# A change to a kernel

A Trainium2 kernel in raw Bass. Each change is traced through the code before it is run; then its result is given, and at the end why.

## The inputs

From the reference program:

~~~python
kernel_name = 'mk_prb_d2_jaxref_r8_e541f4'
~~~

The reference program's inputs, by name, type and shape:

~~~text
L0_attn_x: float32 [8, 512, 128]
L0_attn_ln_gamma: float32 [128]
L0_attn_ln_beta: float32 [128]
L0_attn_w_qkv: float32 [128, 384]
L0_attn_b_qkv: float32 [384]
L0_attn_w_out: float32 [128, 128]
L0_attn_b_out: float32 [128]
L0_ffn_wq: float32 [128, 128]
L0_ffn_wk: float32 [128, 128]
L0_ffn_wv: float32 [128, 128]
L0_ffn_wp: float32 [128, 128]
L0_ffn_wo: float32 [128, 128]
L0_ffn_ln1_g: float32 [128]
L0_ffn_ln1_b: float32 [128]
L0_ffn_ln2_g: float32 [128]
L0_ffn_ln2_b: float32 [128]
L0_ffn_sel_w: float32 [128, 32]
L0_ffn_keys: float32 [32, 128, 128]
L0_ffn_values: float32 [32, 128, 128]
L1_attn_Wqk: float32 [128, 128]
L1_attn_bqk: float32 [128]
L1_attn_gamma: float32 [2, 128]
L1_attn_beta: float32 [2, 128]
L1_attn_Wv: float32 [128, 128]
L1_attn_bv: float32 [128]
L1_attn_rel_emb: float32 [32, 1]
L1_ffn_ln_w: float32 [128]
L1_ffn_ln_b: float32 [128]
L1_ffn_router_w: float32 [128, 8]
L1_ffn_gate_w: float32 [8, 128, 256]
L1_ffn_up_w: float32 [8, 128, 256]
L1_ffn_down_w: float32 [8, 256, 128]
L1_ffn_sh_gate: float32 [128, 256]
L1_ffn_sh_up: float32 [128, 256]
L1_ffn_sh_down: float32 [256, 128]
~~~

## The kernel

This version passes the check below. Parts that the changes do not touch are left out, as marked.

~~~python
from contextlib import ExitStack
import numpy as np
import concourse.bass as bass
from concourse import mybir
ALU = mybir.AluOpType
ACT = mybir.ActivationFunctionType
AX = mybir.AxisListType
F32 = mybir.dt.float32
F32R = mybir.dt.float32r
U32 = mybir.dt.uint32
I32 = mybir.dt.int32
PE_ENGINE = mybir.EngineType.PE
ACT_ENGINE = mybir.EngineType.Activation
POOL_ENGINE = mybir.EngineType.Pool
SP_ENGINE = mybir.EngineType.SP
P = 128
TT = 4
T = P * TT
HD = 8
HG = 4
NG = 4
E0, TOPK = 32, 4
E1 = 8
EPS = 1e-5
MAX_BUCKETS, MAX_DISTANCE = 32, 128
SHIFTS = 7
ERF_P = 0.3275911
FAR = 1e15
ERF_A = (0.254829592, -0.284496736, 1.421413741, -1.453152027, 1.061405429)
(S1, K1), (S2, K2) = [(-float(z.real), float(z.imag) ** 2) for z in np.roots(ERF_A[::-1]) if z.imag > 0]
TOKENS = 4096
ROUNDS = TOKENS // T
KIND = (0, 0, 1, 0, 1, 0, 1, 1) * (ROUNDS - 1) + (0, 0, 1, 0, 0, 1, 1, 1)
HEADS_OF = (0, 1, 0, 2, 1, 3, 2, 3) * (ROUNDS - 1) + (0, 1, 0, 2, 3, 1, 2, 3)
GROUPS = 2 * NG
NPROB = 12
LAST_REL, LAST_PLAIN = (5,) * (ROUNDS - 1) + (4,), 7
PV = (10, 10, 18, 18)
CAP = TOKENS + P
ROW1 = P + 4
TILES0 = TOKENS * TOPK // P + E0
TILES1 = TOKENS // P + E1
TABLES_PLACE = (16 + NPROB + 3 * HG + 3 + 8 + 1 + 4 + 1 + 2 + 1) * T + 2 * TT * 32
LAP_PLACE = 118 * P
SORT0, SORT1 = TILES0 // 4, TILES1 // 4
def attention_steps(rounds):
    slots = {}
    def put(slot, what, g, n=0):
        slots.setdefault(slot, []).append((what, g, n))
# ... lines 50 to 106 left out
LAYER1 = {
# ... lines 108 to 115 left out
            ("s2", 33.9), ("sq", 35.2), ("ex2", 36.5), ("o1", 44.4)),
    "POOL": tuple(("gather", at) for at in (-32.3, -31, -29.7, -28.4, -25.2, -23.9, -21.3, -18.7, -17.4, -14.8, -13.5,
                                            -12.3, -11, -9.7, -8.4, -7.1))
            + tuple(("scatter", at) for at in (26.7, 30.6, 33.1, 37)),
}
TABLES1 = {"PE": (28.6, 29.6, 31), "DVE": (28.8, 29.8, 31.2)}
def layer1_steps(engine, rounds):
    got = []
    for r in range(rounds):
        seen = {}
        for what, at in LAYER1[engine]:
            seen[what] = seen.get(what, -1) + 1
            got.append((PERIOD1 * r + at, (what, r, seen[what])))
        if r == rounds - 1:
            for n, at in enumerate(TABLES1.get(engine, ())):
                got.append((PERIOD1 * r + at, ("table", r, n)))
    return [step for at, step in sorted(got)]
def order_of(steps, names):
    return {step: i for i, step in enumerate(s for s in steps if s[0] in names)}
def build(nc, io, out):
    rounds = io["x"].shape[0]
    steps = attention_steps(rounds)
    order1 = {engine: layer1_steps(engine, rounds) for engine in LAYER1}
    MISC = order_of(steps, ("zT", "v", "shift", "heads", "onT", "out", "x2T", "sel", "rank", "table"))
    PAIR = order_of(steps, ("proj", "rep", "rot"))
    RING1 = order_of(steps, ("max",))
    RING2 = order_of(steps, ("prob",))
    NORM = order_of([s for s in steps if s[2] == 2], ("stats", "ln2_stats"))
    PROJ = order_of(steps, ("proj",))
# ... lines 145 to 147 left out
    xs0 = nc.dram_tensor("xs0", (CAP * E0 + P, P), F32, kind="Internal").ap()
    ys0 = nc.dram_tensor("ys0", (TILES0 * P, P), F32, kind="Internal").ap()
    xs1 = nc.dram_tensor("xs1", (CAP * E1 + P, ROW1), F32, kind="Internal").ap()
    ys1 = nc.dram_tensor("ys1", (TOKENS + TILES1 * P, P), F32, kind="Internal").ap()
    ctx = ExitStack()
    with ctx:
        base = (nc.sbuf_base + 63) // 64 * 64
        cursor = [base]
        def at(name, shape, dt, where):
            return nc.alloc_sbuf_tensor_at(name, shape, dt, offset=where)
        def size(shape):
            return (int(np.prod(shape[1:])) * 4 + 31) // 32 * 32
        def sb(name, shape, dt=F32):
            t = at(name, shape, dt, cursor[0])
            cursor[0] += size(shape)
            return t
        def region(*layouts):
            start, end = cursor[0], cursor[0]
            got = []
            for layout in layouts:
                here = start
                for name, shape, dt in layout:
                    got.append(at(name, shape, dt, here))
                    here += size(shape)
                end = max(end, here)
            cursor[0] = end
            return got
        ident = sb("ident", [P, P])
        strip = sb("strip", [P, NG, 9, 32], F32R)
        headmask = sb("headmask", [P, HG])
        iota = sb("iota", [P, E0])
        room = sb("room", [P, E0])
        tri = sb("tri", [P, P])
        below = sb("below", [P, P])
        ones = sb("ones", [P, P])
        zeros = sb("zeros", [P, ROW1])
        pos_hi = sb("pos_hi", [P, T], F32R)
        pos_lo = sb("pos_lo", [P, T], F32R)
        cos_t = sb("cos_t", [P, T])
# ... lines 187 to 196 left out
        acc_all = sb("acc_all", [P, rounds, TT, P])
# ... lines 198 to 207 left out
        tiles_i = sb("tiles_i", [P, TILES0], I32)
        tiles_f = sb("tiles_f", [P, TILES0])
        spare = sb("spare", [P, 1])
        ids_first = sb("ids_first", [P, TT, ROW1 - P], I32)
        pool_spare = sb("pool_spare", [P, 1])
        (u_hi, u_lo, probs, kmask, qrep, q_hi, q_lo, k_hi, k_lo, krep, negmax, rot_a, rot_b, o_sb, on_tm, out_tm,
         x_in, xn, z_tm, hT0, hT1, rden, src, x2_tm, xk, sg0, eqt, mask0, m8, i8, base0,
         _, pm_f, pos_f, wpart, colrows,
         keys, vals, gate_up, down_w, xinT, hT, key_t, y_tm, chosen, hop,
         _, ends, past, width, expert_i, place_i, tail_i, count, moved, _, zin,
         xn1, z1, xfT, xn1T, qkT, q1T, k1T, ls1, ls2, v1, o1, _, lz, la, lt, lp, sgn, sg, hm, xes, lg, m81, i81,
         mask1, base1, sc1, cvec, zin1, xinT1, sg1, hm1, hmT1, y1_tm, ends1, past1, width1, expert1_i,
         place1_i, tail1_i, count1, slots1, choice1, slot1f, tokens1, apart1, yg, biasl, w_l1, rows1,
         _, prep_t, prep_e, onehot, relc, shift, _, yk) = region(
            [("u_hi", [P, 2, HG, T], F32R), ("u_lo", [P, 2, HG, T], F32R),
             ("probs", [P, NPROB, T], F32), ("kmask", [P, 3 * HG, T], F32R), ("qrep", [P, 3, T], F32R),
             ("q_hi", [P, 2, T], F32R), ("q_lo", [P, 2, T], F32R), ("k_hi", [P, 2, T], F32R),
# ... lines 225 to 242 left out
            [("xn1", [P, 2, TT, P], F32), ("z1", [P, TT, P], F32), ("xfT", [P, T], F32), ("xn1T", [P, T], F32),
             ("qkT", [P, T], F32), ("q1T", [P, T], F32), ("k1T", [P, T], F32), ("ls1", [P, 10 * P], F32),
             ("ls2", [P, 10 * P], F32), ("v1", [P, 2, TT, P], F32), ("o1", [P, T], F32),
             ("weights_place", [P, (E1 + 1) * 6 * P], F32),
             ("lz", [P, 10 * P], F32), ("la", [P, 10 * P], F32), ("lt", [P, 10 * P], F32), ("lp", [P, 10 * P], F32),
             ("sgn", [P, 10 * P], F32), ("sg", [P, 2, T], F32), ("hm", [P, 2, T], F32),
             ("xes", [P, TT, ROW1], F32), ("lg", [P, TT, E1], F32), ("m81", [P, TT, 8], F32), ("i81", [P, TT, 8], U32),
             ("mask1", [P, TT, E1], F32), ("base1", [P, TT, E1], F32),
             ("sc1", [P, TT], F32), ("cvec", [P, 2, TT], F32),
             ("zin1", [P, 3, 4, ROW1], F32), ("xinT1", [P, 2, T], F32), ("sg1", [P, 4, 2 * P], F32),
             ("hm1", [P, 2, 4, 2 * P], F32), ("hmT1", [P, 2, 2 * T], F32), ("y1_tm", [P, 2, 4, P], F32),
             ("ends1", [E1, 32], F32), ("past1", [E1, TILES1], F32),
             ("width1", [E1, 32], F32), ("expert1_i", [1, TILES1], I32), ("place1_i", [1, TILES1], I32),
             ("tail1_i", [1, E1], I32),
             ("count1", [E1, 32], F32),
             ("slots1", [P, TT], I32), ("choice1", [P, TT], F32), ("slot1f", [P, TT], F32), ("tokens1", [P, TILES1], I32), ("apart1", [P, 4], F32),
             ("yg", [P, 2, TOPK, TT, P], F32), ("biasl", [P, T], F32), ("w_l1", [P, 2, P], F32), ("rows1", [P, 1, P], F32)],
            [("bias_place", [P, LAP_PLACE], F32), ("prep_t", [P, T + P], F32), ("prep_e", [P, T + P], F32),
             ("onehot", [MAX_BUCKETS, T + P], F32), ("relc", [MAX_BUCKETS, 1], F32), ("shift", [P, 2, SHIFTS], F32)],
            [("home_place", [P, LAP_PLACE], F32), ("yk", [P, rounds, TT, P], F32)])
        assert cursor[0] <= nc.sbuf_usable_end, (cursor[0], nc.sbuf_usable_end)
        def bank(name, shape):
            return ctx.enter_context(nc.psum_tensor(name, shape, F32))
        ring1 = bank("ring1", [P, 2, T])
        ring2 = bank("ring2", [P, 2, T])
        acc = bank("acc", [P, T])
        pair = bank("pair", [P, 2, T])
        misc = bank("misc", [P, T])
        def sem(name):
            return ctx.enter_context(nc.semaphore(name))
# ... lines 273 to 318 left out
        zeroed = sem("zeroed")
# ... lines 320 to 338 left out
        fin_free = sem("fin_free")
# ... lines 340 to 343 left out
        rows1_ready = sem("rows1_ready")
# ... lines 345 to 349 left out
        lap_used = sem("lap_used")
        s1_ready = sem("s1_ready")
        s2_ready = sem("s2_ready")
        scattered1 = sem("scattered1")
        gates_full = sem("gates_full")
        gates_free = sem("gates_free")
        ups_full = sem("ups_full")
# ... lines 357 to 360 left out
        erf_ready = sem("erf_ready")
        down_full = sem("down_full")
        o1_ready = sem("o1_ready")
        zin1_full = [sem(f"zin1_full{i}") for i in range(3)]
        y1_stored = [sem(f"y1_stored{i}") for i in range(2)]
        xinT1_full = sem("xinT1_full")
        xinT1_ready = sem("xinT1_ready")
# ... lines 368 to 371 left out
        hmT1_ready = [sem(f"hmT1_ready{a}") for a in range(2)]
        y1_full = sem("y1_full")
        y1_ready = sem("y1_ready")
        gathered1 = [sem(f"gathered1_{i}") for i in range(rounds)]
        out_ready = sem("out_ready")
        out_stored = sem("out_stored")
        (C_BQ, C_BK, C_GA, C_BA, C_G1, C_B1, C_BQK, C_GM0, C_GM1, C_BE0, C_BE1, C_LW, C_LB, C_Z, C_LN5, C_HALF, C_S1, C_S2) = range(18)
        R_BV, R_BO, R_G2, R_B2 = range(4)
        R_BV1 = 0
        ENGINES = 5
        def col(c):
            return cols[:, c:c + 1]
        def tiles(ap):
            return ap.rearrange("p (t c) -> p t c", t=TT)
        def flat(ap):
            return ap.rearrange("p t c -> p (t c)")
        def rel(g):
            return KIND[g] == 0
        def rel_count(g):
            return g // GROUPS * NG + HEADS_OF[g]
        def u_of(g):
            return HEADS_OF[g] % 2
        LAP = [0, 4 * P, 7 * P, 9 * P, 10 * P]
        LAP_STD = (0.25 * np.pi) ** 0.5 * 2 ** 0.5
        LAP_MU = 0.5 ** 0.5
        def gate_turn(r, j):
            return 3 * r + j
        def up_turn(r, j):
            return 6 * r + j
        ACT_FIRST = ((ident[:, :], io["eye"]), (pm_f[:, :], io["wp"]), (headmask[:, :], io["headmask"]),
                     (w_att[:, 1, 0:P], io["wq"]), (w_att[:, 1, P:2 * P], io["wk"]))
        ACT_LOADS = ((w_att[:, 1, 2 * P:3 * P], io["wv"]), (w_att[:, 0, :], io["w_qkv"]), (sin_t[:, :], io["sin"]),
                     (rows[:, R_BV, :], io["b_qkv"][2 * P:3 * P].partition_broadcast(P)),
                     (rows[:, R_BO, :], io["b_out"].partition_broadcast(P)))
        SP_LOADS = ((krep[96:P, :], io["ones_rows"]), (pos_f[:, :], io["pos"]), (cos_t[:, :], io["cos"]))
        LATE_LOADS = ((w_o[:, 0, :], io["w_out"]), (w_o[:, 1, :], io["wo"]),
# ... lines 408 to 413 left out
        BIAS_LOADS = ((onehot[:, :], io["onehot"]), (relc[:, :], io["rel_emb"]), (shift[:, :], io["shift"]))
        N_FIRST, N_LOADS, N_LATE = C_Z + len(ACT_FIRST), len(ACT_LOADS) + len(SP_LOADS), len(LATE_LOADS)
        block = ctx.enter_context(nc.Block())
        @block.sync
        def _(sp):
            sp.dma_start(x_in[:, :, :], io["x"][0].rearrange("(t p) c -> p t c", p=P)).then_inc(x_loaded, 16)
            for c, ap in ((C_BQ, io["b_qkv"][0:P]), (C_BK, io["b_qkv"][P:2 * P]), (C_GA, io["ga"]),
# ... lines 421 to 423 left out
                          (C_LW, io["ln_w"]), (C_LB, io["ln_b"])):
                sp.dma_start(colrows[c:c + 1, :], ap.rearrange("(a p) -> a p", a=1)).then_inc(first_loaded, 16)
            for dst, ap in SP_LOADS:
                sp.dma_start(dst, ap).then_inc(w_loaded, 16)
            for dst, ap in LATE_LOADS:
                sp.dma_start(dst, ap).then_inc(late_loaded, 16)
            sp.wait_ge(pool_prep, 10)
            sp.dma_start(xs0[CAP * E0:CAP * E0 + P, :], zeros[:, 0:P]).then_inc(zeroed, 16)
            sp.dma_start(xs1[CAP * E1:CAP * E1 + P, :], zeros[:, :]).then_inc(zeroed, 16)
            for it in range(1, rounds):
                sp.wait_ge(x_used, it)
                sp.dma_start(x_in[:, :, :], io["x"][it].rearrange("(t p) c -> p t c", p=P)).then_inc(x_loaded, 16)
# ... lines 436 to 440 left out
            def zero_tails(n_e, tail_t, sorted_rows, width, total, count):
                sp.wait_ge(tail_ready, count)
                for e in range(0, n_e, 4):
                    tails = nc.values_load_multi_w_load_instructions(
                        tail_t[0:1, e:e + 4], [SP_ENGINE], min_val=0, max_val=CAP * n_e - P,
                        skip_runtime_bounds_check_because="an expert has at most all tokens")[1]
                    for j in range(4):
                        sp.dma_start(sorted_rows[bass.ds(tails[j], P), :], zeros[:, 0:width]).then_inc(zeroed, 16)
                sp.wait_ge(zeroed, total * 16)
            zero_tails(E0, tail_i, xs0, P, 2 + E0, 1)
            sp.wait_ge(scattered, rounds * TT * TOPK * 16)
            sp.wait_ge(table_dve, 3)
            places = {}
            def load_rows(s):
                if s % 2 == 0:
                    places[0] = nc.values_load_multi_w_load_instructions(
                        place_i[0:1, 4 * s:4 * s + 8], [SP_ENGINE], min_val=0, max_val=CAP * E0,
                        skip_runtime_bounds_check_because="the row is cut off at the tile of zeros")[1]
                for j in range(3):
                    sp.dma_start(zin[:, s % 4, j, :], xs0[bass.ds(places[0][4 * (s % 2) + j], P), :])\
                        .then_inc(zin_full[s % 4], 16)
# ... lines 462 to 465 left out
            def store_rows(s):
                sp.dma_start(ys0[4 * P * s:4 * P * (s + 1), :].rearrange("(j p) c -> p j c", p=P), y_tm[:, s % 3, :, :])\
                    .then_inc(y_stored[s % 3], 16)
# ... lines 469 to 489 left out
            for dst, ap in BIAS_LOADS:
                sp.dma_start(dst, ap).then_inc(bias_loaded, 16)
            def load_rows1(s):
                places = nc.values_load_multi_w_load_instructions(
                    place1_i[0:1, 4 * s:4 * s + 4], [SP_ENGINE], min_val=0, max_val=CAP * E1,
                    skip_runtime_bounds_check_because="the row is cut off at the tile of zeros")[1]
                for j in range(4):
                    sp.dma_start(zin1[:, s % 3, j, :], xs1[bass.ds(places[j], P), :]).then_inc(zin1_full[s % 3], 16)
            zero_tails(E1, tail1_i, xs1, ROW1, 2 + E0 + E1, 2)
            sp.wait_ge(scattered1, rounds * TT * 16)
            sp.wait_ge(table_dve, 6)
            for s in range(3):
                load_rows1(s)
            for s in range(SORT1 - 3):
                sp.wait_ge(xinT1_full, s + 1)
                sp.wait_ge(xinT1_ready, s + 1)
                load_rows1(s + 3)
            for i in range(2):
                sp.wait_ge(y1_stored[i], 64 * len(range(i, SORT1, 2)))
            for r in range(rounds):
                sp.dma_start(yk[:, r, :, :], ys1[T * r:T * (r + 1), :].rearrange("(t p) c -> p t c", p=P))\
                    .then_inc(gathered1[r], 16)
            for r in range(rounds):
                sp.wait_ge(out_ready, r + 1)
                sp.dma_start(out[r].rearrange("(t p) c -> p t c", p=P), acc_all[:, r, :, :]).then_inc(out_stored, 16)
            sp.wait_ge(out_stored, rounds * 16)
        @block.gpsimd
        def _(pool):
            done = [0]
            def after(ins):
                done[0] += 1
                ins.then_inc(pool_step, 1)
                pool.wait_ge(pool_step, done[0])
            def settle():
                pool.tensor_tensor(pool_spare[:, :], neghalf[:, 0:1], neghalf[:, 0:1], ALU.add)
            pool.iota(ids_first[:, :, :], [[P, TT], [0, ROW1 - P]], base=0, channel_multiplier=1)
            pool.memset(neghalf[:, :], -0.5).then_inc(pool_prep, 1)
            pool.memset(vext[:, :, :, :, :], 0.0).then_inc(pool_prep, 1)
            pool.memset(negmax[:, :, :, :], 0.0).then_inc(pool_prep, 1)
            pool.memset(cums[:, 0, :], 0.0).then_inc(pool_prep, 1)
            pool.memset(cums1[:, 0, :], 0.0).then_inc(pool_prep, 1)
            pool.memset(ones[:, :], 1.0).then_inc(pool_prep, 1)
            pool.memset(zeros[:, :], 0.0).then_inc(pool_prep, 1)
            pool.wait_ge(pool_prep, 7)
            pool.memset(vext[:, :, :, :, HD:HD + 1], 1.0).then_inc(pool_prep, 1)
            pool.iota(tiles_i[:, :], [[P, TILES0]], base=0, channel_multiplier=0).then_inc(pool_prep, 1)
            pool.iota(zeros[:, P:P + 1].bitcast(I32), [[P, 1]], base=TOKENS, channel_multiplier=1).then_inc(pool_prep, 1)
            pool.wait_ge(pool_prep, 10)
            def power(n, width):
                pool.wait_ge(var_ready, n + 1)
                pool.tensor_tensor(rstd[:, 0:width], var[:, 0:width], neghalf[:, 0:width], ALU.pow)\
                    .then_inc(rstd_ready, 1)
# ... lines 542 to 603 left out
            for what, r, n in order1["POOL"]:
# ... lines 605 to 614 left out
                elif what == "scatter":
                    if n == 0:
                        pool.wait_ge(rows1_ready, r + 1)
                        pool.wait_ge(xes_ready, r + 1)
                    pool.indirect_dma_start(
                        xs1, bass.IndirectOffsetOnAxis(slots1[:, n:n + 1], 0), xes[:, n, :], None,
                        ).then_inc(scattered1, 16)
            for g in range(SORT1):
                pool.wait_ge(y1_ready, g + 1)
                for j in range(4):
                    pool.indirect_dma_start(
                        ys1, bass.IndirectOffsetOnAxis(tokens1[:, 4 * g + j:4 * g + j + 1], 0), y1_tm[:, g % 2, j, :], None,
                        ).then_inc(y1_stored[g % 2], 16)
        @block.scalar
        def _(act):
            done = [0]
            def after(ins):
                done[0] += 1
                ins.then_inc(act_step, 1)
                act.wait_ge(act_step, done[0])
            for dst, ap in ACT_FIRST:
                act.dma_start(dst, ap).then_inc(first_loaded, 16)
            for dst, ap in ACT_LOADS:
                act.dma_start(dst, ap).then_inc(w_loaded, 16)
            act.wait_ge(pe_prep, 1)
            act.activation(q_hi[:, 0, 0:P], misc[:, 0:P], ACT.Copy).then_inc(act_prep, 1)
            act.wait_ge(pe_prep, 3)
            part = ring1[:, 0, :].rearrange("p (g c) -> p g c", g=NG)
# ... lines 643 to 700 left out
            def load_fourth(s):
                if s % 2 == 0:
                    fourth[0] = nc.values_load_multi_w_load_instructions(
                        place_i[0:1, 4 * s:4 * s + 8], [ACT_ENGINE], min_val=0, max_val=CAP * E0,
                        skip_runtime_bounds_check_because="the row is cut off at the tile of zeros")[1]
                act.dma_start(zin[:, s % 4, 3, :], xs0[bass.ds(fourth[0][4 * (s % 2) + 3], P), :])\
                    .then_inc(fourth_full[s % 4], 16)
# ... lines 708 to 727 left out
            for what, r, n in order1["ACT"]:
# ... lines 729 to 748 left out
                elif what == "scexp":
                    act.wait_ge(top1_ready, r + 1)
                    act.activation(sc1[:, :], m81[:, :, 0], ACT.Exp, scale=-1.0).then_inc(scexp_ready, 1)
                elif what == "v1":
                    act.wait_ge(side1_free, SIDE1["v1l", r, 0] + 1)
# ... lines 754 to 761 left out
                elif what == "xes":
                    act.wait_ge(score_ready, r + 1)
                    act.wait_ge(side2_full, SIDE2["xeT", r, 0] + 1)
                    if r:
                        act.wait_ge(scattered1, r * TT * 16)
                    for t in range(TT):
                        ins = act.activation(xes[:, t, 0:P], pair[:, 1, t * P:(t + 1) * P], ACT.Copy, scale=sc1[:, t:t + 1])
                    ins.then_inc(xes_ready, 1)
                elif what == "abs":
                    act.wait_ge(ups_free, up_turn(r, 3) + 1)
# ... lines 772 to 819 left out
        def _(pe):
# ... lines 821 to 829 left out
            def expert_tables(n_e, n_t, cum, width_t, past_t, n):
                if n == 0:
                    pe.matmul(misc[0:32, 128:128 + n_e], ones[:, 0:32], cum, start=True, stop=True)
                    return pe.matmul(misc[0:n_e, 0:32], cum, ones[:, 0:32], start=True, stop=True)
                if n == 1:
                    pe.matmul(misc[0:n_e, 64:96], tri[0:n_e, 0:n_e], width_t[0:n_e, 0:1].to_broadcast([n_e, 32]),
                              start=True, stop=True)
                    return pe.matmul(misc[:, 448:448 + n_e], width_t[0:n_e, 0:1].to_broadcast([n_e, P]),
                                     below[0:n_e, 0:n_e], start=True, stop=True)
                pe.matmul(misc[:, 0:n_t], ones[0:n_e, :], past_t[0:n_e, :], start=True, stop=True)
                return pe.matmul(misc[:, 256:256 + n_t], width_t[0:n_e, 1:2].to_broadcast([n_e, P]), past_t[0:n_e, :],
                                 start=True, stop=True)
            def misc_turn(step):
                if MISC[step]:
                    pe.wait_ge(misc_free, MISC[step])
            def transposed(step, src_tm):
                misc_turn(step)
                for t in range(TT):
                    ins = pe.transpose(misc[:, t * P:(t + 1) * P], src_tm[:, t * P:(t + 1) * P], ident[:, :])
                ins.then_inc(misc_full, 1)
            def token_major(step, lhs, rhs, width):
                misc_turn(step)
                for t in range(TT):
                    ins = pe.matmul(misc[:, t * width:(t + 1) * width], lhs[:, t * P:(t + 1) * P], rhs,
                                    start=True, stop=True)
                ins.then_inc(misc_full, 1)
            def pair_turn(step):
                if PAIR[step]:
                    pe.wait_ge(pair_free, PAIR[step])
# ... lines 859 to 1013 left out
            def misc1_turn(what, r):
                if MISC1[what, r, 0]:
                    pe.wait_ge(misc1_free, MISC1[what, r, 0])
            def side1_turn(what, r):
                if SIDE1[what, r, 0]:
                    pe.wait_ge(side1_free, SIDE1[what, r, 0])
            def gates_turn(i):
                if i >= 2:
                    pe.wait_ge(gates_free, i - 1)
            def ups_turn(i):
                if i >= 2:
                    pe.wait_ge(ups_free, i - 1)
# ... lines 1026 to 1123 left out
            pe.wait_ge(misc1_free, len(MISC1))
            pe.wait_ge(fin_free, rounds)
            of_group1 = {}
            for s in range(SORT1 + 3):
                if s < SORT1:
                    pe.wait_ge(zin1_full[s % 3], 64 * (s // 3 + 1))
                    if s >= 1:
                        pe.wait_ge(xinT1_ready, s)
                    for j in range(4):
                        ins = pe.transpose(ring1[:, 0, j * P:(j + 1) * P], zin1[:, s % 3, j, 0:P], ident[:, :])
                    ins.then_inc(xinT1_full, 1)
                g = s - 1
                if 0 <= g < SORT1:
                    of_group1[g] = nc.values_load_multi_w_load_instructions(
                        expert1_i[0:1, 4 * g:4 * g + 4], [PE_ENGINE], min_val=0, max_val=(E1 - 1) * 2 * P,
                        skip_runtime_bounds_check_because="the expert's number is cut off at the last one")[1]
                    pe.wait_ge(xinT1_ready, g + 1)
                    for j in range(4):
                        if g and j % 2 == 0:
# ... lines 1143 to 1170 left out
        def _(dve):
            done = [0]
            def after(ins):
                done[0] += 1
                ins.then_inc(dve_step, 1)
                dve.wait_ge(dve_step, done[0])
            def settle():
                dve.memset(spare[:, :], 0.0)
# ... lines 1179 to 1195 left out
            def norm_scale(src_tm, dst_tm, c, tiles_of):
                for t in tiles_of:
                    ins = dve.tensor_scalar(dst_tm[:, t, :], src_tm[:, t, :], mv[:, t, 0:1], rstd[:, c + t:c + t + 1],
                                            ALU.subtract, ALU.mult)
                return ins
# ... lines 1201 to 1217 left out
            def expert_tables(n_e, n_t, unit, tail_t, count_t, ends_t, width_t, past_t, expert_t, place_t, n):
                if n == 0:
                    dve.tensor_tensor(tail_t[:, :], misc[0:1, 128:128 + n_e], room[0:1, 0:n_e], ALU.add)\
                        .then_inc(tail_ready, 1)
                    after(dve.tensor_copy(count_t[:, 0:1], misc[0:n_e, 0:1]))
                    after(dve.tensor_scalar(ends_t[:, :], tiles_f[0:n_e, 0:32], count_t[:, 0:1], None, ALU.is_lt))
                    after(dve.tensor_reduce(count_t[:, 1:2], ends_t[:, :], AX.X, ALU.add))
                    after(dve.tensor_scalar(width_t[:, 0:1], count_t[:, 1:2], float(P), None, ALU.mult))
                    dve.tensor_scalar(width_t[:, 1:2], count_t[:, 1:2], float(-P), float(CAP), ALU.mult, ALU.add)\
                        .then_inc(table_dve, 1)
                elif n == 1:
                    if n_e == E0:
                        dve.tensor_tensor(moved[:, :], misc[:, 448:448 + n_e], room[:, 0:n_e], ALU.subtract)
                    after(dve.tensor_copy(count_t[:, 2:3], misc[0:n_e, 64:65]))
                    dve.tensor_scalar(past_t[:, :], tiles_f[0:n_e, 0:n_t], count_t[:, 2:3], None, ALU.is_ge)\
                        .then_inc(table_dve, 1)
                else:
                    dve.tensor_scalar(expert_t[:, :], misc[0:1, 0:n_t], float(n_e - 1), float(unit), ALU.min, ALU.mult)
                    after(dve.tensor_tensor(past_t[0:1, :], misc[0:1, 256:256 + n_t], tiles_f[0:1, 0:n_t], ALU.add))
                    dve.tensor_scalar(place_t[:, :], past_t[0:1, :], float(CAP * n_e), None, ALU.min)\
                        .then_inc(table_dve, 1)
            def misc_filled(step):
                dve.wait_ge(misc_full, MISC[step] + 1)
# ... lines 1241 to 1456 left out
            for what, r, n in order1["DVE"]:
# ... lines 1458 to 1508 left out
                elif what == "scx":
                    dve.wait_ge(scexp_ready, r + 1)
                    after(dve.tensor_scalar(sc1[:, :], sc1[:, :], 1.0, None, ALU.add))
                    dve.reciprocal(sc1[:, :], sc1[:, :]).then_inc(score_ready, 1)
                elif what == "rank":
                    dve.wait_ge(misc1_full, MISC1["rank", r, 0] + 1)
                    dve.tensor_tensor(base1[:, :, :], misc[:, 0:TT * E1].rearrange("p (t e) -> p t e", t=TT),
                                      room[:, 0:E1].unsqueeze(1).to_broadcast(full), ALU.add).then_inc(misc1_free, 1)
                    dve.wait_ge(misc1_free, MISC1["rank", r, 0] + 1)
                    after(dve.tensor_tensor(base1[:, :, :], base1[:, :, :], mask1[:, :, :], ALU.mult))
                    after(dve.tensor_reduce(slot1f[:, :], base1[:, :, :], AX.X, ALU.add))
                    if r:
                        dve.wait_ge(scattered1, r * TT * 16)
                    dve.tensor_scalar(xes[:, :, P:ROW1].bitcast(I32), ids_first[:, :, :], float(T * r), None, ALU.add)
                    dve.tensor_copy(slots1[:, :], slot1f[:, :]).then_inc(rows1_ready, 1)
                elif what == "table":
                    dve.wait_ge(misc1_full, MISC1[what, r, n] + 1)
                    expert_tables(E1, TILES1, 2 * P, tail1_i, count1, ends1, width1, past1, expert1_i, place1_i, n)
# ... lines 1527 to 1563 left out
                    dve.scalar_tensor_tensor(la[:, :], la[:, :], -1.0, sgn[:, :], ALU.add, ALU.mult).then_inc(erf_ready, 1)
                elif what == "fin":
                    dve.wait_ge(side2_full, SIDE2["fin", r, 0] + 1)
                    dve.tensor_tensor(acc_all[:, r, :, :], acc_all[:, r, :, :], tiles(pair[:, 1, :]), ALU.add)\
                        .then_inc(fin_free, 1)
            for s in range(SORT1 + 3):
                if s < SORT1:
                    dve.wait_ge(xinT1_full, s + 1)
                    if s >= 2:
                        dve.wait_ge(gu_full, 4 * (s - 1))
                    ids = zin1[:, s % 3, :, P].bitcast(I32)
                    after(dve.scalar_tensor_tensor(apart1[:, :], ids, float(TOKENS), tiles_f[:, 4 * s:4 * s + 4],
                                                   ALU.is_ge, ALU.mult))
                    dve.tensor_tensor(tokens1[:, 4 * s:4 * s + 4], ids, apart1[:, :], ALU.add)
                    dve.tensor_copy(xinT1[:, s % 2, :], ring1[:, 0, :]).then_inc(xinT1_ready, 1)
                g = s - 1
                if 0 <= g < SORT1:
                    for a in range(2):
# ... lines 1582 to 1584 left out
                        dve.tensor_tensor(hm1[:, g % 2, 2 * a:2 * a + 2, :], sg1[:, 2 * a:2 * a + 2, :],
                                          (ring2, pair)[a][:, :, 2 * P:4 * P], ALU.mult).then_inc(hm1_ready, 1)
                g = s - 2
                if 0 <= g < SORT1:
                    dve.wait_ge(hmT1_full, 2 * g + 2)
                    if g >= 2:
                        dve.wait_ge(y1_full, g - 1)
                    dve.tensor_copy(hmT1[:, g % 2, T:2 * T], misc[:, :]).then_inc(hmT1_ready[1], 1)
                g = s - 3
                if g >= 0:
                    dve.wait_ge(y1_full, g + 1)
                    if g >= 2:
                        dve.wait_ge(y1_stored[g % 2], 64 * (g // 2))
                    dve.tensor_copy(flat(y1_tm[:, g % 2, :, :]), ring1[:, 1, :]).then_inc(y1_ready, 1)
            for r in range(rounds):
                dve.wait_ge(gathered1[r], 16)
                dve.tensor_tensor(acc_all[:, r, :, :], acc_all[:, r, :, :], yk[:, r, :, :], ALU.add)\
                    .then_inc(out_ready, 1)
_INS = {"x": "L0_attn_x", "ga": "L0_attn_ln_gamma", "ba": "L0_attn_ln_beta", "w_qkv": "L0_attn_w_qkv",
        "b_qkv": "L0_attn_b_qkv", "w_out": "L0_attn_w_out", "b_out": "L0_attn_b_out", "wq": "L0_ffn_wq",
        "wk": "L0_ffn_wk", "wv": "L0_ffn_wv", "wp": "L0_ffn_wp", "wo": "L0_ffn_wo", "ln1_g": "L0_ffn_ln1_g",
# ... lines 1606 to 1629 left out
    onehot = np.arange(MAX_BUCKETS)[:, None] == bucket[None, :]
# ... lines 1631 to 1635 left out
def kernel(**inputs):
    import concourse.bacc as _bacc
    from concourse.bass_utils import run_bass_kernel_spmd as _run
    nc = _bacc.Bacc("TRN2", target_bir_lowering=False, num_devices=1)
    arrays = {short: np.ascontiguousarray(inputs[name]) for short, name in _INS.items()}
    arrays.update({name: np.ascontiguousarray(a, dtype=np.float32) for name, a in _tables().items()})
    io = {name: nc.dram_tensor(f"in_{name}", a.shape, F32, kind="ExternalInput").ap() for name, a in arrays.items()}
    out = nc.dram_tensor("out_0", arrays["x"].shape, F32, kind="ExternalOutput").ap()
    build(nc, io, out)
    r = _run(nc, [{f"in_{name}": a for name, a in arrays.items()}], core_ids=[0])
    return r.results[0]["out_0"]
~~~

## The check

Each version is built for the chip and then run in the instruction-level simulator with its race detector on. The run must end, and the outputs must be finite and agree with the reference within bounds. A version can fail by a data race, a semaphore race, a deadlock, NaN or inf, wrong values, a read of memory that it has not written, or a refusal by the build. The simulator fills memory that was never written with NaN and refuses most reads of bytes that still belong to an earlier tile.

## Change 1, to the kernel above

~~~diff
--- before.py
+++ after.py
@@ -37,7 +37,9 @@
 LAST_REL, LAST_PLAIN = (5,) * (ROUNDS - 1) + (4,), 7
 PV = (10, 10, 18, 18)
 CAP = TOKENS + P
-ROW1 = P + 4
+HEAD1 = P + 4
+ROW1 = HEAD1 + P
+NZIN1 = 6
 TILES0 = TOKENS * TOPK // P + E0
 TILES1 = TOKENS // P + E1
 TABLES_PLACE = (16 + NPROB + 3 * HG + 3 + 8 + 1 + 4 + 1 + 2 + 1) * T + 2 * TT * 32
@@ -116,7 +118,7 @@
             ("s2", 33.9), ("sq", 35.2), ("ex2", 36.5), ("o1", 44.4)),
     "POOL": tuple(("gather", at) for at in (-32.3, -31, -29.7, -28.4, -25.2, -23.9, -21.3, -18.7, -17.4, -14.8, -13.5,
                                             -12.3, -11, -9.7, -8.4, -7.1))
-            + tuple(("scatter", at) for at in (26.7, 30.6, 33.1, 37)),
+            + tuple(("scatter", at) for at in (50, 51.5, 53, 54.5)),
 }
 TABLES1 = {"PE": (28.6, 29.6, 31), "DVE": (28.8, 29.8, 31.2)}
 def layer1_steps(engine, rounds):
@@ -148,7 +150,6 @@
     xs0 = nc.dram_tensor("xs0", (CAP * E0 + P, P), F32, kind="Internal").ap()
     ys0 = nc.dram_tensor("ys0", (TILES0 * P, P), F32, kind="Internal").ap()
     xs1 = nc.dram_tensor("xs1", (CAP * E1 + P, ROW1), F32, kind="Internal").ap()
-    ys1 = nc.dram_tensor("ys1", (TOKENS + TILES1 * P, P), F32, kind="Internal").ap()
     ctx = ExitStack()
     with ctx:
         base = (nc.sbuf_base + 63) // 64 * 64
@@ -180,7 +181,7 @@
         tri = sb("tri", [P, P])
         below = sb("below", [P, P])
         ones = sb("ones", [P, P])
-        zeros = sb("zeros", [P, ROW1])
+        zeros = sb("zeros", [P, HEAD1])
         pos_hi = sb("pos_hi", [P, T], F32R)
         pos_lo = sb("pos_lo", [P, T], F32R)
         cos_t = sb("cos_t", [P, T])
@@ -208,7 +209,7 @@
         tiles_i = sb("tiles_i", [P, TILES0], I32)
         tiles_f = sb("tiles_f", [P, TILES0])
         spare = sb("spare", [P, 1])
-        ids_first = sb("ids_first", [P, TT, ROW1 - P], I32)
+        ids_first = sb("ids_first", [P, TT, HEAD1 - P], I32)
         pool_spare = sb("pool_spare", [P, 1])
         (u_hi, u_lo, probs, kmask, qrep, q_hi, q_lo, k_hi, k_lo, krep, negmax, rot_a, rot_b, o_sb, on_tm, out_tm,
          x_in, xn, z_tm, hT0, hT1, rden, src, x2_tm, xk, sg0, eqt, mask0, m8, i8, base0,
@@ -216,9 +217,9 @@
          keys, vals, gate_up, down_w, xinT, hT, key_t, y_tm, chosen, hop,
          _, ends, past, width, expert_i, place_i, tail_i, count, moved, _, zin,
          xn1, z1, xfT, xn1T, qkT, q1T, k1T, ls1, ls2, v1, o1, _, lz, la, lt, lp, sgn, sg, hm, xes, lg, m81, i81,
-         mask1, base1, sc1, cvec, zin1, xinT1, sg1, hm1, hmT1, y1_tm, ends1, past1, width1, expert1_i,
-         place1_i, tail1_i, count1, slots1, choice1, slot1f, tokens1, apart1, yg, biasl, w_l1, rows1,
-         _, prep_t, prep_e, onehot, relc, shift, _, yk) = region(
+         mask1, base1, sc1, cvec, ends1, past1, width1, expert1_i,
+         place1_i, tail1_i, count1, slots1, choice1, slot1f, tokens1, yg, biasl, w_l1, rows1,
+         _, prep_t, prep_e, onehot, relc, shift, zin1, xinT1, _, sg1, hm1, hmT1, y1_tm) = region(
             [("u_hi", [P, 2, HG, T], F32R), ("u_lo", [P, 2, HG, T], F32R),
              ("probs", [P, NPROB, T], F32), ("kmask", [P, 3 * HG, T], F32R), ("qrep", [P, 3, T], F32R),
              ("q_hi", [P, 2, T], F32R), ("q_lo", [P, 2, T], F32R), ("k_hi", [P, 2, T], F32R),
@@ -246,20 +247,20 @@
              ("weights_place", [P, (E1 + 1) * 6 * P], F32),
              ("lz", [P, 10 * P], F32), ("la", [P, 10 * P], F32), ("lt", [P, 10 * P], F32), ("lp", [P, 10 * P], F32),
              ("sgn", [P, 10 * P], F32), ("sg", [P, 2, T], F32), ("hm", [P, 2, T], F32),
-             ("xes", [P, TT, ROW1], F32), ("lg", [P, TT, E1], F32), ("m81", [P, TT, 8], F32), ("i81", [P, TT, 8], U32),
+             ("xes", [P, 2, TT, ROW1], F32), ("lg", [P, TT, E1], F32), ("m81", [P, TT, 8], F32), ("i81", [P, TT, 8], U32),
              ("mask1", [P, TT, E1], F32), ("base1", [P, TT, E1], F32),
              ("sc1", [P, TT], F32), ("cvec", [P, 2, TT], F32),
-             ("zin1", [P, 3, 4, ROW1], F32), ("xinT1", [P, 2, T], F32), ("sg1", [P, 4, 2 * P], F32),
-             ("hm1", [P, 2, 4, 2 * P], F32), ("hmT1", [P, 2, 2 * T], F32), ("y1_tm", [P, 2, 4, P], F32),
              ("ends1", [E1, 32], F32), ("past1", [E1, TILES1], F32),
              ("width1", [E1, 32], F32), ("expert1_i", [1, TILES1], I32), ("place1_i", [1, TILES1], I32),
              ("tail1_i", [1, E1], I32),
              ("count1", [E1, 32], F32),
-             ("slots1", [P, TT], I32), ("choice1", [P, TT], F32), ("slot1f", [P, TT], F32), ("tokens1", [P, TILES1], I32), ("apart1", [P, 4], F32),
+             ("slots1", [P, 2, TT], I32), ("choice1", [P, TT], F32), ("slot1f", [P, TT], F32), ("tokens1", [P, TILES1], I32),
              ("yg", [P, 2, TOPK, TT, P], F32), ("biasl", [P, T], F32), ("w_l1", [P, 2, P], F32), ("rows1", [P, 1, P], F32)],
             [("bias_place", [P, LAP_PLACE], F32), ("prep_t", [P, T + P], F32), ("prep_e", [P, T + P], F32),
              ("onehot", [MAX_BUCKETS, T + P], F32), ("relc", [MAX_BUCKETS, 1], F32), ("shift", [P, 2, SHIFTS], F32)],
-            [("home_place", [P, LAP_PLACE], F32), ("yk", [P, rounds, TT, P], F32)])
+            [("zin1", [P, NZIN1, 4, ROW1], F32), ("xinT1", [P, 2, T], F32)],
+            [("behind_weights", [P, 2 * E0 * P + (E1 + 1) * 6 * P], F32), ("sg1", [P, 4, 2 * P], F32),
+             ("hm1", [P, 2, 4, 2 * P], F32), ("hmT1", [P, 2, 2 * T], F32), ("y1_tm", [P, 2, 4, P], F32)])
         assert cursor[0] <= nc.sbuf_usable_end, (cursor[0], nc.sbuf_usable_end)
         def bank(name, shape):
             return ctx.enter_context(nc.psum_tensor(name, shape, F32))
@@ -350,7 +351,7 @@
         lap_used = sem("lap_used")
         s1_ready = sem("s1_ready")
         s2_ready = sem("s2_ready")
-        scattered1 = sem("scattered1")
+        scattered1 = [sem(f"scattered1_{b}") for b in range(2)]
         gates_full = sem("gates_full")
         gates_free = sem("gates_free")
         ups_full = sem("ups_full")
@@ -361,7 +362,7 @@
         erf_ready = sem("erf_ready")
         down_full = sem("down_full")
         o1_ready = sem("o1_ready")
-        zin1_full = [sem(f"zin1_full{i}") for i in range(3)]
+        zin1_full = [sem(f"zin1_full{i}") for i in range(NZIN1)]
         y1_stored = [sem(f"y1_stored{i}") for i in range(2)]
         xinT1_full = sem("xinT1_full")
         xinT1_ready = sem("xinT1_ready")
@@ -372,9 +373,6 @@
         hmT1_ready = [sem(f"hmT1_ready{a}") for a in range(2)]
         y1_full = sem("y1_full")
         y1_ready = sem("y1_ready")
-        gathered1 = [sem(f"gathered1_{i}") for i in range(rounds)]
-        out_ready = sem("out_ready")
-        out_stored = sem("out_stored")
         (C_BQ, C_BK, C_GA, C_BA, C_G1, C_B1, C_BQK, C_GM0, C_GM1, C_BE0, C_BE1, C_LW, C_LB, C_Z, C_LN5, C_HALF, C_S1, C_S2) = range(18)
         R_BV, R_BO, R_G2, R_B2 = range(4)
         R_BV1 = 0
@@ -429,7 +427,7 @@
                 sp.dma_start(dst, ap).then_inc(late_loaded, 16)
             sp.wait_ge(pool_prep, 10)
             sp.dma_start(xs0[CAP * E0:CAP * E0 + P, :], zeros[:, 0:P]).then_inc(zeroed, 16)
-            sp.dma_start(xs1[CAP * E1:CAP * E1 + P, :], zeros[:, :]).then_inc(zeroed, 16)
+            sp.dma_start(xs1[CAP * E1:CAP * E1 + P, 0:HEAD1], zeros[:, :]).then_inc(zeroed, 16)
             for it in range(1, rounds):
                 sp.wait_ge(x_used, it)
                 sp.dma_start(x_in[:, :, :], io["x"][it].rearrange("(t p) c -> p t c", p=P)).then_inc(x_loaded, 16)
@@ -445,7 +443,7 @@
                         tail_t[0:1, e:e + 4], [SP_ENGINE], min_val=0, max_val=CAP * n_e - P,
                         skip_runtime_bounds_check_because="an expert has at most all tokens")[1]
                     for j in range(4):
-                        sp.dma_start(sorted_rows[bass.ds(tails[j], P), :], zeros[:, 0:width]).then_inc(zeroed, 16)
+                        sp.dma_start(sorted_rows[bass.ds(tails[j], P), 0:width], zeros[:, 0:width]).then_inc(zeroed, 16)
                 sp.wait_ge(zeroed, total * 16)
             zero_tails(E0, tail_i, xs0, P, 2 + E0, 1)
             sp.wait_ge(scattered, rounds * TT * TOPK * 16)
@@ -494,25 +492,19 @@
                     place1_i[0:1, 4 * s:4 * s + 4], [SP_ENGINE], min_val=0, max_val=CAP * E1,
                     skip_runtime_bounds_check_because="the row is cut off at the tile of zeros")[1]
                 for j in range(4):
-                    sp.dma_start(zin1[:, s % 3, j, :], xs1[bass.ds(places[j], P), :]).then_inc(zin1_full[s % 3], 16)
-            zero_tails(E1, tail1_i, xs1, ROW1, 2 + E0 + E1, 2)
-            sp.wait_ge(scattered1, rounds * TT * 16)
+                    sp.dma_start(zin1[:, s % NZIN1, j, :], xs1[bass.ds(places[j], P), :])\
+                        .then_inc(zin1_full[s % NZIN1], 16)
+            zero_tails(E1, tail1_i, xs1, HEAD1, 2 + E0 + E1, 2)
+            for b in range(2):
+                sp.wait_ge(scattered1[b], rounds // 2 * TT * 16)
             sp.wait_ge(table_dve, 6)
-            for s in range(3):
+            for s in range(NZIN1):
                 load_rows1(s)
-            for s in range(SORT1 - 3):
-                sp.wait_ge(xinT1_full, s + 1)
-                sp.wait_ge(xinT1_ready, s + 1)
-                load_rows1(s + 3)
+            for s in range(SORT1 - NZIN1):
+                sp.wait_ge(y1_ready, s + 1)
+                load_rows1(s + NZIN1)
             for i in range(2):
                 sp.wait_ge(y1_stored[i], 64 * len(range(i, SORT1, 2)))
-            for r in range(rounds):
-                sp.dma_start(yk[:, r, :, :], ys1[T * r:T * (r + 1), :].rearrange("(t p) c -> p t c", p=P))\
-                    .then_inc(gathered1[r], 16)
-            for r in range(rounds):
-                sp.wait_ge(out_ready, r + 1)
-                sp.dma_start(out[r].rearrange("(t p) c -> p t c", p=P), acc_all[:, r, :, :]).then_inc(out_stored, 16)
-            sp.wait_ge(out_stored, rounds * 16)
         @block.gpsimd
         def _(pool):
             done = [0]
@@ -522,7 +514,7 @@
                 pool.wait_ge(pool_step, done[0])
             def settle():
                 pool.tensor_tensor(pool_spare[:, :], neghalf[:, 0:1], neghalf[:, 0:1], ALU.add)
-            pool.iota(ids_first[:, :, :], [[P, TT], [0, ROW1 - P]], base=0, channel_multiplier=1)
+            pool.iota(ids_first[:, :, :], [[P, TT], [0, HEAD1 - P]], base=0, channel_multiplier=1)
             pool.memset(neghalf[:, :], -0.5).then_inc(pool_prep, 1)
             pool.memset(vext[:, :, :, :, :], 0.0).then_inc(pool_prep, 1)
             pool.memset(negmax[:, :, :, :], 0.0).then_inc(pool_prep, 1)
@@ -616,15 +608,16 @@
                     if n == 0:
                         pool.wait_ge(rows1_ready, r + 1)
                         pool.wait_ge(xes_ready, r + 1)
+                        pool.wait_ge(fin_free, r + 1)
                     pool.indirect_dma_start(
-                        xs1, bass.IndirectOffsetOnAxis(slots1[:, n:n + 1], 0), xes[:, n, :], None,
-                        ).then_inc(scattered1, 16)
+                        xs1, bass.IndirectOffsetOnAxis(slots1[:, r % 2, n:n + 1], 0), xes[:, r % 2, n, :], None,
+                        ).then_inc(scattered1[r % 2], 16)
             for g in range(SORT1):
                 pool.wait_ge(y1_ready, g + 1)
                 for j in range(4):
                     pool.indirect_dma_start(
-                        ys1, bass.IndirectOffsetOnAxis(tokens1[:, 4 * g + j:4 * g + j + 1], 0), y1_tm[:, g % 2, j, :], None,
-                        ).then_inc(y1_stored[g % 2], 16)
+                        out.rearrange("b t c -> (b t) c"), bass.IndirectOffsetOnAxis(tokens1[:, 4 * g + j:4 * g + j + 1], 0),
+                        y1_tm[:, g % 2, j, :], None, bounds_check=TOKENS - 1, oob_is_err=False).then_inc(y1_stored[g % 2], 16)
         @block.scalar
         def _(act):
             done = [0]
@@ -762,10 +755,10 @@
                 elif what == "xes":
                     act.wait_ge(score_ready, r + 1)
                     act.wait_ge(side2_full, SIDE2["xeT", r, 0] + 1)
-                    if r:
-                        act.wait_ge(scattered1, r * TT * 16)
+                    if r >= 2:
+                        act.wait_ge(scattered1[r % 2], r // 2 * TT * 16)
                     for t in range(TT):
-                        ins = act.activation(xes[:, t, 0:P], pair[:, 1, t * P:(t + 1) * P], ACT.Copy, scale=sc1[:, t:t + 1])
+                        ins = act.activation(xes[:, r % 2, t, 0:P], pair[:, 1, t * P:(t + 1) * P], ACT.Copy, scale=sc1[:, t:t + 1])
                     ins.then_inc(xes_ready, 1)
                 elif what == "abs":
                     act.wait_ge(ups_free, up_turn(r, 3) + 1)
@@ -1126,11 +1119,11 @@
             of_group1 = {}
             for s in range(SORT1 + 3):
                 if s < SORT1:
-                    pe.wait_ge(zin1_full[s % 3], 64 * (s // 3 + 1))
+                    pe.wait_ge(zin1_full[s % NZIN1], 64 * (s // NZIN1 + 1))
                     if s >= 1:
                         pe.wait_ge(xinT1_ready, s)
                     for j in range(4):
-                        ins = pe.transpose(ring1[:, 0, j * P:(j + 1) * P], zin1[:, s % 3, j, 0:P], ident[:, :])
+                        ins = pe.transpose(ring1[:, 0, j * P:(j + 1) * P], zin1[:, s % NZIN1, j, 0:P], ident[:, :])
                     ins.then_inc(xinT1_full, 1)
                 g = s - 1
                 if 0 <= g < SORT1:
@@ -1517,10 +1510,10 @@
                     dve.wait_ge(misc1_free, MISC1["rank", r, 0] + 1)
                     after(dve.tensor_tensor(base1[:, :, :], base1[:, :, :], mask1[:, :, :], ALU.mult))
                     after(dve.tensor_reduce(slot1f[:, :], base1[:, :, :], AX.X, ALU.add))
-                    if r:
-                        dve.wait_ge(scattered1, r * TT * 16)
-                    dve.tensor_scalar(xes[:, :, P:ROW1].bitcast(I32), ids_first[:, :, :], float(T * r), None, ALU.add)
-                    dve.tensor_copy(slots1[:, :], slot1f[:, :]).then_inc(rows1_ready, 1)
+                    if r >= 2:
+                        dve.wait_ge(scattered1[b], r // 2 * TT * 16)
+                    dve.tensor_scalar(xes[:, b, :, P:HEAD1].bitcast(I32), ids_first[:, :, :], float(T * r), None, ALU.add)
+                    dve.tensor_copy(slots1[:, b, :], slot1f[:, :]).then_inc(rows1_ready, 1)
                 elif what == "table":
                     dve.wait_ge(misc1_full, MISC1[what, r, n] + 1)
                     expert_tables(E1, TILES1, 2 * P, tail1_i, count1, ends1, width1, past1, expert1_i, place1_i, n)
@@ -1564,17 +1557,14 @@
                     dve.scalar_tensor_tensor(la[:, :], la[:, :], -1.0, sgn[:, :], ALU.add, ALU.mult).then_inc(erf_ready, 1)
                 elif what == "fin":
                     dve.wait_ge(side2_full, SIDE2["fin", r, 0] + 1)
-                    dve.tensor_tensor(acc_all[:, r, :, :], acc_all[:, r, :, :], tiles(pair[:, 1, :]), ALU.add)\
+                    dve.tensor_tensor(xes[:, b, :, HEAD1:ROW1], acc_all[:, r, :, :], tiles(pair[:, 1, :]), ALU.add)\
                         .then_inc(fin_free, 1)
             for s in range(SORT1 + 3):
                 if s < SORT1:
                     dve.wait_ge(xinT1_full, s + 1)
                     if s >= 2:
                         dve.wait_ge(gu_full, 4 * (s - 1))
-                    ids = zin1[:, s % 3, :, P].bitcast(I32)
-                    after(dve.scalar_tensor_tensor(apart1[:, :], ids, float(TOKENS), tiles_f[:, 4 * s:4 * s + 4],
-                                                   ALU.is_ge, ALU.mult))
-                    dve.tensor_tensor(tokens1[:, 4 * s:4 * s + 4], ids, apart1[:, :], ALU.add)
+                    dve.tensor_copy(tokens1[:, 4 * s:4 * s + 4], zin1[:, s % NZIN1, :, P].bitcast(I32))
                     dve.tensor_copy(xinT1[:, s % 2, :], ring1[:, 0, :]).then_inc(xinT1_ready, 1)
                 g = s - 1
                 if 0 <= g < SORT1:
@@ -1595,11 +1585,8 @@
                     dve.wait_ge(y1_full, g + 1)
                     if g >= 2:
                         dve.wait_ge(y1_stored[g % 2], 64 * (g // 2))
-                    dve.tensor_copy(flat(y1_tm[:, g % 2, :, :]), ring1[:, 1, :]).then_inc(y1_ready, 1)
-            for r in range(rounds):
-                dve.wait_ge(gathered1[r], 16)
-                dve.tensor_tensor(acc_all[:, r, :, :], acc_all[:, r, :, :], yk[:, r, :, :], ALU.add)\
-                    .then_inc(out_ready, 1)
+                    dve.tensor_tensor(y1_tm[:, g % 2, :, :], tiles(ring1[:, 1, :]), zin1[:, g % NZIN1, :, HEAD1:ROW1], ALU.add)\
+                        .then_inc(y1_ready, 1)
 _INS = {"x": "L0_attn_x", "ga": "L0_attn_ln_gamma", "ba": "L0_attn_ln_beta", "w_qkv": "L0_attn_w_qkv",
         "b_qkv": "L0_attn_b_qkv", "w_out": "L0_attn_w_out", "b_out": "L0_attn_b_out", "wq": "L0_ffn_wq",
         "wk": "L0_ffn_wk", "wv": "L0_ffn_wv", "wp": "L0_ffn_wp", "wo": "L0_ffn_wo", "ln1_g": "L0_ffn_ln1_g",
~~~

### Trace

1. The hunks, in order.
- Constants: `HEAD1 = 132`, `ROW1 = 260`, `NZIN1 = 6`.
- Pool "scatter" times move from 26.7..37 to 50..54.5.
- DRAM `ys1` is removed, and `xs1` rows widen to 260.
- `zeros` and `ids_first` keep their old sizes under `HEAD1`.
- Region: `zin1` and `xinT1` start a layout of their own; `sg1`, `hm1`, `hmT1`, `y1_tm` go behind `behind_weights`; `xes` and `slots1` get two slots; `yk` and `apart1` go.
- Semaphores: `scattered1` becomes two, `zin1_full` six; `gathered1`, `out_ready`, `out_stored` go.
- SP: zero writes to `xs1` cover columns 0:132; loads cover six slots and pace on `y1_ready`; the final loads and stores go.
- Pool: the scatter also waits `fin_free`; the last scatter goes to `out` with a bounds check.
- ACT and DVE: `xes` slots; "fin" writes `xes[..., HEAD1:ROW1]`; the ids copy is plain; the `y1_tm` write adds the residual.

2. Space and overlap. `zin1` takes 6*4*260*4 = 24960 B and `xinT1` 4096 B, so they occupy 0..29056 of the region. The layer 1 layout there holds `xn1` 4096, six tensors of 2048 (`z1`, `xfT`, `xn1T`, `qkT`, `q1T`, `k1T`), `ls1` and `ls2` 5120 each, `v1` 4096 and `o1` 2048. That ends at 32768, and `weights_place` (27648 B) ends at 60416. `behind_weights` is (8192+6912)*4 = 60416 B, so `sg1`..`y1_tm` lie at 60416..84992, over `lz`..`sgn`, which end at 86016. The weights are not covered. The layer 1 layout gains 6208 B for `xes` and loses more than 30 KiB, so the region does not grow from it.

3. Could `zin1` loads overwrite live layer 1 data? SP first waits `scattered1[b] >= 256` for both b. The last scatter follows `pool.wait_ge(fin_free, r + 1)` with r = 7. The DVE "fin" waits for the PE's side2 turn, and matmuls complete in program order. ACT's printed last step is "o1" at 44.4. Some consumer lines are left out, but the printed chain goes through the end of round 7. The `sg1` and `hm1` writes come after PE's `pe.wait_ge(fin_free, rounds)`. No unordered pair shows.

4. `xes` slots. Rounds 0 and 1 write without a wait, in slots 0 and 1. At r = 2 ACT and DVE wait `scattered1[0] >= 64`, which is round 0's four scatters. At r = 7 they wait `scattered1[1] >= 192`, which is rounds 1, 3 and 5. No scatter of round r can be in flight then, since it needs `rows1_ready` r+1 and `xes_ready` r+1, so only one set of increments can meet each wait. "fin" writes columns 132:260 of slot b without its own wait. Its cover is the "rank" wait earlier on DVE, given that "rank" precedes the tables at 28.8 and "fin" ends the round; the table of times is left out. The name `b` is not defined in printed DVE lines; whether the loop head sets it is left out, and no verdict rests on it.

5. Does moving the scatters make a cycle? Scatter r waits for fin r. Fin r needs gathers r, which precede on Pool at -32.3..-7.1 against +50. Rank r+2 needs scatter r, and nothing printed for fin r needs round r+2. Gathers of later rounds that fall before scatter r depend on earlier buffer releases; those lines are left out, and no cycle shows.

6. Load pacing. SORT1 = 40//4 = 10. SP loads groups 0..5, then s = 0..3 load groups 6..9. Load 6 waits `y1_ready >= 1`, when DVE has added group 0 from slot 0. That add sits in trip 3, which needs only groups 0..3, so no deadlock. The PE waits 64 on slot 0 for s = 0, 128 for s = 6, and 64 on slot 3 for s = 3; s = 9 waits 128 on slot 3. PE's transposes and DVE's id copy of a slot are earlier than that group's `y1_ready`: the first by `dve.wait_ge(xinT1_full, s + 1)`, the second by VectorE's strict FIFO. The removed SP waits on `xinT1_full` and `xinT1_ready` are implied.

7. Operands. `tiles(ring1[:, 1, :])` is [128,4,128] from PSUM, the residual slice is [128,4,128] from SBUF with stride 260, and the output has the same shape. The Trainium skill's PSUM page allows one PSUM tensor input on VectorE. "fin" likewise has one PSUM input. The ids copy is int32 to int32 with values below 4224, exact in fp32.

8. The final store. `out` seen as 4096 rows receives each token from its single expert. Padding rows carry ids 4096..4223 from `zeros[:, P:P+1]`, above `TOKENS - 1`, so the bounds check drops them and `apart1` is no longer needed. Each `y1_stored` ends at 5*64 = 320, which SP waits for, so the removed output waits are replaced.

9. Who writes columns 132:260 of `xs1` before they are loaded? Scatters write full rows of 260 for rows below each expert's count. The tail rows are written by `sorted_rows[bass.ds(tails[j], P), 0:width]` with width 132, and the shared tile by `xs1[CAP * E1:CAP * E1 + P, 0:HEAD1]`. The load is `zin1[:, s % NZIN1, j, :]` from `xs1[bass.ds(places[j], P), :]`, all 260 columns. Is any padding row really loaded? The real tiles number at most 32 + 7 = 39 for 4096 tokens in eight experts, while 40 tiles are loaded, so at least one load starts at `CAP * E1`, the shared tile. There 128 rows of 128 columns come from DRAM that nothing has written. Before the change `zeros[:, :]` covered the whole row. This is certain for every input and schedule.

10. Does that content reach compute? Transposes read only 0:P, which is zeroed, so real rows are not polluted. The new add reads `zin1[:, g % NZIN1, :, HEAD1:ROW1]` for all rows, so padding rows of `y1_tm` become NaN. They are then dropped by index, so `out` would stay finite. The fault is therefore not in final values; it is the read of unwritten scratch memory, followed by NaN in a DVE result on the way.

11. Weighing. Semaphores, slots and placement hold where printed. The certain finding is step 9: the load of never-written `xs1` columns, met before the NaN add of step 10. The check names a read of unwritten memory as a failure, and it comes first. If the simulator tolerates such a copy and the unused NaN rows, the version would pass, which leaves real doubt. The forecast is a failure at that read, with NaN on the way as the nearest alternative.

Verdict before the run: it reads memory that it has not written, or goes out of bounds (chance of passing: 35 in 100).

### Result

The version produced NaN or inf.

~~~text
NonfiniteError: xs1 has 6272 nan elements, 18.846153846153847%
~~~

## Trying a fix

Step 9 found this fault. Of the 33,280 elements in a 128 by 260 load from `xs1`, 6272 are NaN: 49 padding rows times columns 132:260. That is a partly filled tile, not the shared one. Both zero writes need those columns; extra DMAs from `zeros[:, 0:P]` cost no SBUF.

~~~diff
--- before.py
+++ after.py
@@ -429,4 +429,5 @@
             sp.dma_start(xs0[CAP * E0:CAP * E0 + P, :], zeros[:, 0:P]).then_inc(zeroed, 16)
             sp.dma_start(xs1[CAP * E1:CAP * E1 + P, 0:HEAD1], zeros[:, :]).then_inc(zeroed, 16)
+            sp.dma_start(xs1[CAP * E1:CAP * E1 + P, HEAD1:ROW1], zeros[:, 0:P]).then_inc(zeroed, 16)
             for it in range(1, rounds):
                 sp.wait_ge(x_used, it)
@@ -445,6 +446,9 @@
                     for j in range(4):
                         sp.dma_start(sorted_rows[bass.ds(tails[j], P), 0:width], zeros[:, 0:width]).then_inc(zeroed, 16)
+                        if width > P:
+                            sp.dma_start(sorted_rows[bass.ds(tails[j], P), width:width + P], zeros[:, 0:P])\
+                                .then_inc(zeroed, 16)
                 sp.wait_ge(zeroed, total * 16)
-            zero_tails(E0, tail_i, xs0, P, 2 + E0, 1)
+            zero_tails(E0, tail_i, xs0, P, 3 + E0, 1)
             sp.wait_ge(scattered, rounds * TT * TOPK * 16)
             sp.wait_ge(table_dve, 3)
@@ -495,5 +499,5 @@
                     sp.dma_start(zin1[:, s % NZIN1, j, :], xs1[bass.ds(places[j], P), :])\
                         .then_inc(zin1_full[s % NZIN1], 16)
-            zero_tails(E1, tail1_i, xs1, HEAD1, 2 + E0 + E1, 2)
+            zero_tails(E1, tail1_i, xs1, HEAD1, 3 + E0 + 2 * E1, 2)
             for b in range(2):
                 sp.wait_ge(scattered1[b], rounds // 2 * TT * 16)
~~~

Every padding row and the shared tile get all 260 columns before a load. The `zeroed` totals become 35 and then 51 DMAs, matching one extra shared write and eight extra tail writes. The paired writes touch disjoint columns, and the tails lie past the scattered rows. The remaining risks are a left-out wait on `zeroed`, and a later fault in the bounds-checked store to `out` or the new `zin1` reuse, which the failed load hid. Chance of passing: 83 in 100.

The patched version failed with a semaphore race.

~~~text
SemaphoreRace: Activation (I-9495) waits for semaphore $146 zeroed >= 544, which can be met by SP (I-262) (incremented it to 64), SP (I-267) (incremented it to 80), SP (I-272) (incremented it to 96), SP (I-277) (incremented it to 112), SP (I-291) (incremented it to 128), SP (I-296) (incremented it to 144), SP (I-301) (incremented it to 160), SP (I-306) (incremented it to 176), SP (I-320) (incremented it to 192), SP (I-325) (incremented it to 208), SP (I-330) (incremented it to 224), SP (I-335) (incremented it to 240), SP (I-349) (incremented it to 256), SP (I-354) (incremented it to 272), SP (I-359) (incremented it to 288), SP (I-364) (incremented it to 304), SP (I-378) (incremented it to 320), SP (I-383) (incremented it to 336), SP (I-388) (incremented it to 352), SP (I-393) (incremented it to 368), SP (I-407) (incremented it to 384), SP (I-412) (incremented it to 400), SP (I-417) (incremented it to 416), SP (I-422) (incremented it to 432), SP (I-436) (incremented it to 448), SP (I-441) (incremented it to 464), SP (I-446) (incremented it to 480), SP (I-451) (incremented it to 496), 
~~~

### A second try, on top of the first

The first try's cause stands, but where it placed one write fell short. The Activation engine has a wait, in a left-out line, for `zeroed` >= 544. That is 34 * 16, the unpatched first total `2 + E0`: two shared-tile writes and 32 tails. The patch put a third shared write among them, so there were 35 increments, 560 in all. 34 of them can meet 544 while one tail write is still in flight, as the SP entries show; the message is cut after 496. The printed SP total was raised, but the left-out wait was not. The repair here is to issue no extra `zeroed` increment until SP has waited for the original 34. Just before `zero_tails(E1, ...)` is such a place, after the wait that ends `zero_tails(E0, ...)`. The extra tail writes already come later.

~~~diff
--- before.py
+++ after.py
@@ -429,5 +429,4 @@
             sp.dma_start(xs0[CAP * E0:CAP * E0 + P, :], zeros[:, 0:P]).then_inc(zeroed, 16)
             sp.dma_start(xs1[CAP * E1:CAP * E1 + P, 0:HEAD1], zeros[:, :]).then_inc(zeroed, 16)
-            sp.dma_start(xs1[CAP * E1:CAP * E1 + P, HEAD1:ROW1], zeros[:, 0:P]).then_inc(zeroed, 16)
             for it in range(1, rounds):
                 sp.wait_ge(x_used, it)
@@ -450,5 +449,5 @@
                                 .then_inc(zeroed, 16)
                 sp.wait_ge(zeroed, total * 16)
-            zero_tails(E0, tail_i, xs0, P, 3 + E0, 1)
+            zero_tails(E0, tail_i, xs0, P, 2 + E0, 1)
             sp.wait_ge(scattered, rounds * TT * TOPK * 16)
             sp.wait_ge(table_dve, 3)
@@ -499,4 +498,5 @@
                     sp.dma_start(zin1[:, s % NZIN1, j, :], xs1[bass.ds(places[j], P), :])\
                         .then_inc(zin1_full[s % NZIN1], 16)
+            sp.dma_start(xs1[CAP * E1:CAP * E1 + P, HEAD1:ROW1], zeros[:, 0:P]).then_inc(zeroed, 16)
             zero_tails(E1, tail1_i, xs1, HEAD1, 3 + E0 + 2 * E1, 2)
             for b in range(2):
~~~

The first phase again has exactly 34 DMAs, so 544 means all of them. The shared write and 16 layer 1 tail writes are ordered after those counted increments and cannot race with the Activation wait. SP then waits for 51 * 16 = 816 before any `zin1` load. Remaining risks are a left-out wait for the old total of 672, which seems unlikely because SP issues every `zin1` load, and a later fault in slot reuse or the bounded store. Chance of passing: 85 in 100.

The patched version passed the check.

The run confirms that full-width padding rows and an unchanged first `zeroed` phase pass the check; the patched version was not run on a chip. It cures the fault with real initialisation and adds no wait. It gives up the early place of one shared-tile write and needs nine more DMAs. The second forecast guessed that no left-out wait needed the old total of 672. No other printed place shows the same slip.

## Why change 1 failed

The rule on data is the checker's, from the first message: what this copy reads must be finite. Before the change each padding write covered the whole 132-column row, so the load met no unwritten column.

The second rule is that of a wait for at least a count: among DMA increments of 16, one that the wait did not count must be ordered after the wait or after the increments that it counted. Before the first try the layer 1 tail writes followed SP's own wait for the first phase; the third shared write did not.

By the code only the checker objects to the unwritten columns: transposes read columns 0:P, the ids column is written in every row, the residual add is per row, and padding ids of at least `TOKENS` are dropped by `bounds_check=TOKENS - 1`. Stale bytes would stay out of `out` (chip not run).

The trace in hindsight. Step 9 decided the case by pairing the 132-column zero writes with the 260-column load, but the kind of failure forecast was not right. Step 11 put the failure at that load, which holds, but its ranking of "NaN on the way as the nearest alternative" is false: the report is the NaN itself, met at the copy, where step 10 placed NaN only in a later DVE result. Step 9 leaned on the shared tile, while the count points to an expert's tail, which it also named. The sums in step 2 recount correctly. Step 4 left `b` open and steps 3 to 5 rested partly on left-out lines. The patched version keeps the same slots, `b`, scatter times and pacing, so those doubts are settled for the simulator only.

To carry over. When a change widens the rows of a DRAM scratch buffer, compare the columns that every initialising write covers with the columns that each load copies, for padding rows as well as data rows. A later step that discards those rows does not stop a check on the load. When a repair adds a DMA to a counted semaphore, raise the count in every wait that must now include it, order it after each wait that does not count it or after the increments which that wait counts, or give it another semaphore.
